# A change to a kernel

A Trainium2 kernel in Tile for eight cores. Each change is traced through the code before it is run; then its result is given, and at the end why.

## The inputs

From the reference program:

~~~python
kernel_name = 'mk_seq_preln_d1_jaxref_r8_53ecdb'
~~~

The reference program's inputs, by name, type and shape, before any split over the cores:

~~~text
L0_attn_input_states: bfloat16 [2, 512, 512]
L0_attn_in_proj_w: bfloat16 [18560, 512]
L0_attn_conv_w: bfloat16 [10240, 1, 4]
L0_attn_conv_b: bfloat16 [10240]
L0_attn_dt_bias: bfloat16 [128]
L0_attn_A_log: bfloat16 [128]
L0_attn_D: bfloat16 [128]
L0_attn_norm_w: bfloat16 [8192]
L0_attn_out_w: bfloat16 [512, 8192]
L0_ffn_w1: bfloat16 [1376, 512]
L0_ffn_w3: bfloat16 [1376, 512]
L0_ffn_w2: bfloat16 [512, 1376]
L0_ffn_lora_A1: bfloat16 [16, 512]
L0_ffn_lora_B1: bfloat16 [1376, 16]
L0_ffn_lora_A3: bfloat16 [16, 512]
L0_ffn_lora_B3: bfloat16 [1376, 16]
L0_ffn_lora_A2: bfloat16 [16, 1376]
L0_ffn_lora_B2: bfloat16 [512, 16]
~~~

## The kernel

This version passes the check below.

~~~python
import concourse.bass as bass
from concourse import mybir
from concourse.masks import make_identity
AF = mybir.ActivationFunctionType
ALU = mybir.AluOpType
BF = mybir.dt.bfloat16
F32 = mybir.dt.float32
GROUP = [list(range(8))]
ALL = ("core_a", "core_b", "hbm")
EPS = 1e-5
def input_shard_spec():
    return {
        "L0_attn_dt_bias": (ALL,),
        "L0_attn_A_log": (ALL,),
        "L0_attn_D": (ALL,),
        "L0_attn_norm_w": (ALL,),
        "L0_attn_out_w": (None, ALL),
    }
def kernel(tc, ins, outs):
    nc = tc.nc
    ins = {k: v[:] for k, v in ins.items()}
    V, S, G, PE, SY = nc.vector, nc.scalar, nc.gpsimd, nc.tensor, nc.sync
    x = ins["L0_attn_input_states"]
    w_in = ins["L0_attn_in_proj_w"]
    conv_w = ins["L0_attn_conv_w"]
    conv_b = ins["L0_attn_conv_b"]
    out = outs[0]
    pid = nc.partition_id()
    with (
        tc.sbuf_pool(name="const", bufs=1) as cp,
        tc.sbuf_pool(name="work", bufs=2) as wp,
        tc.psum_pool(name="psum", bufs=1) as pp,
    ):
        def one(name):
            return pp.tile([128, 512], F32, tag="one", bufs=4, name=name)
        def big(name):
            return pp.tile([128, 1024], F32, tag="big", bufs=2, name=name)
        S.preload_act_table_set("natural_log_exp_and_others")
        x_sb = cp.tile([128, 8, 512], BF, name="x_sb", tag="xp")
        xr = x.rearrange("b (a p) f -> p (b a) f", p=128)
        wdtT = cp.tile([128, 4, 16], BF, name="wdtT")
        wbcT = cp.tile([128, 4, 256], BF, name="wbcT")
        wxT = cp.tile([128, 4, 1024], BF, name="wxT", tag="wx")
        wgT = cp.tile([128, 4, 1024], BF, name="wgT", tag="wg")
        wdn = cp.tile([16, 512], BF, name="wdn")
        owT = cp.tile([128, 8, 512], BF, name="owT")
        cw = cp.tile([128, 10, 4], BF, name="cw")
        alog = cp.tile([128, 16], BF, name="alog")
        dtb = cp.tile([128, 16], BF, name="dtb")
        dsk = cp.tile([128, 16], BF, name="dsk")
        cbb = cp.tile([128, 10], BF, name="cbb")
        nw = cp.tile([128, 8], BF, name="nw")
        def load_x(q):
            SY.dma_start(out=x_sb[:, 2 * q:2 * q + 2, :], in_=xr[:, 2 * q:2 * q + 2, :])
        def load_wx(q):
            SY.dma_start_transpose(out=wxT[:, :, 512 * q:512 * q + 512],
                                   in_=w_in[bass.ds(8192 + pid * 1024 + 512 * q, 512), :])
        SY.dma_start(out=x_sb[:, 0, :], in_=xr[:, 0, :])
        SY.dma_start(out=x_sb[:, 1, :], in_=xr[:, 1, :])
        load_x(1)
        load_wx(0)
        load_x(2)
        load_x(3)
        load_wx(1)
        ident = cp.tile([128, 128], BF, name="ident")
        make_identity(nc, ident[:])
        ones = cp.tile([128, 128], BF, name="ones")
        V.memset(ones[:], 1.0)
        mhalf = cp.tile([128, 8], F32, name="mhalf")
        V.memset(mhalf[:], -0.5)
        epsc = cp.tile([128, 1], F32, name="epsc")
        V.memset(epsc[:], EPS)
        tri = cp.tile([128, 128], BF, name="tri")
        G.affine_select(out=tri[:], in_=ones[:], compare_op=ALU.is_ge, fill=0.0, base=0,
                        pattern=[[1, 128]], channel_multiplier=-1)
        tgt = cp.tile([128, 128], BF, name="tgt")
        G.affine_select(out=tgt[:], in_=ones[:], compare_op=ALU.is_gt, fill=0.0, base=0,
                        pattern=[[-1, 128]], channel_multiplier=1)
        G.dma_start(out=wdn[:], in_=w_in[bass.ds(18432 + pid * 16, 16), :])
        for hh in range(2):
            G.dma_start(out=cw[:, 8 + hh, :], in_=conv_w[bass.ds(8192 + 1024 * hh + pid * 128, 128), 0, :])
        G.dma_start(out=cw[:, 0:8, :],
                    in_=conv_w[bass.ds(pid * 1024, 1024), 0, :].rearrange("(j p) k -> p j k", p=128))
        G.dma_start(out=dtb[:], in_=ins["L0_attn_dt_bias"].unsqueeze(0).to_broadcast([128, 16]))
        G.dma_start(out=alog[:], in_=ins["L0_attn_A_log"].unsqueeze(0).to_broadcast([128, 16]))
        for q in range(2):
            SY.dma_start_transpose(out=wbcT[:, :, 128 * q:128 * q + 128],
                                   in_=w_in[bass.ds(16384 + 1024 * q + pid * 128, 128), :])
        SY.dma_start(out=cbb[:, 0:8], in_=conv_b[bass.ds(pid * 1024, 1024)].rearrange("(j p) -> p j", p=128))
        for hh in range(2):
            SY.dma_start(out=cbb[:, 8 + hh:9 + hh], in_=conv_b[bass.ds(8192 + 1024 * hh + pid * 128, 128)].unsqueeze(1))
        SY.dma_start(out=nw[:], in_=ins["L0_attn_norm_w"].rearrange("(j p) -> p j", p=128))
        SY.dma_start(out=dsk[:], in_=ins["L0_attn_D"].unsqueeze(0).to_broadcast([128, 16]))
        SY.dma_start_transpose(out=wgT[:], in_=w_in[bass.ds(pid * 1024, 1024), :])
        SY.dma_start_transpose(out=owT[:], in_=ins["L0_attn_out_w"])
        w1T = cp.tile([128, 4, 1376], BF, name="w1T")
        w3T = cp.tile([128, 4, 1376], BF, name="w3T")
        aT = cp.tile([128, 4, 64], BF, name="aT")
        a2T = cp.tile([128, 11, 16], BF, name="a2T")
        bnat = cp.tile([128, 11, 64], BF, name="bnat")
        b2nat = cp.tile([128, 4, 16], BF, name="b2nat")
        SEG = [[0, 1, 2, 3], [4, 5, 6], [7]]
        xown = [cp.tile([16 * len(sg), 512], BF, name=f"xown{z}") for z, sg in enumerate(SEG)]
        sel = cp.tile([128, 4, 64], BF, name="sel")
        def load_ffn_a():
            SY.dma_start_transpose(out=w1T[:], in_=ins["L0_ffn_w1"])
            SY.dma_start_transpose(out=w3T[:], in_=ins["L0_ffn_w3"])
            SY.dma_start_transpose(out=aT[:, :, 0:16], in_=ins["L0_ffn_lora_A1"])
            SY.dma_start_transpose(out=aT[:, :, 32:48], in_=ins["L0_ffn_lora_A3"])
            SY.dma_start_transpose(out=a2T[:, 0:10, :], in_=ins["L0_ffn_lora_A2"][:, 0:1280])
            SY.dma_start_transpose(out=a2T[:, 10:11, :], in_=ins["L0_ffn_lora_A2"][:, 1248:1376])
            G.memset(a2T[0:32, 10, :], 0.0)
        def load_ffn_b():
            w2T = cp.tile([128, 11, 512], BF, name="w2T", tag="w2")
            SY.dma_start_transpose(out=w2T[:, 0:10, :], in_=ins["L0_ffn_w2"][:, 0:1280])
            SY.dma_start_transpose(out=w2T[:, 10:11, :], in_=ins["L0_ffn_w2"][:, 1248:1376])
            G.memset(w2T[0:32, 10, :], 0.0)
            for c0, nm in ((0, "L0_ffn_lora_B1"), (32, "L0_ffn_lora_B3")):
                SY.dma_start(out=bnat[:, 0:10, c0:c0 + 16], in_=ins[nm][0:1280, :].rearrange("(t p) r -> p t r", p=128))
                SY.dma_start(out=bnat[:, 10, c0:c0 + 16], in_=ins[nm][1248:1376, :])
            SY.dma_start(out=b2nat[:], in_=ins["L0_ffn_lora_B2"].rearrange("(t p) r -> p t r", p=128))
            for z, sg in enumerate(SEG):
                for e, i in enumerate(sg):
                    b, c = divmod(i, 4)
                    SY.dma_start(out=xown[z][16 * e:16 * e + 16, :], in_=x[b, bass.ds(128 * c + pid * 16, 16), :])
            return w2T
        rx = cp.tile([128, 3, 2048], BF, name="rx", tag="w2")
        zero = cp.tile([128, 512], BF, name="zero", tag="mine0")
        V.memset(zero[:], 0.0)
        rx2 = cp.tile([128, 2048], BF, name="rx2", tag="part0")
        trix = rx[:, 0, :].rearrange("p (t h) -> p t h", h=16)
        diag = cp.tile([128, 24, 128], BF, name="diag")
        V.memset(aT[:], 0.0)
        V.memset(bnat[:], 0.0)
        G.memset(sel[:], 0.0)
        for c in range(4):
            G.tensor_copy(sel[:, c, 16 * c:16 * c + 16], ident[:, 0:16])
            for r in range(1, 8):
                G.tensor_tensor(sel[:, c, 16 * c:16 * c + 16], sel[:, c, 16 * c:16 * c + 16],
                                ident[:, 16 * r:16 * r + 16], ALU.add)
        cwf = cp.tile([128, 40], F32, name="cwf")
        cbf = cp.tile([128, 10], F32, name="cbf")
        nwf = cp.tile([128, 8], F32, name="nwf")
        xnT = cp.tile([128, 4, 1024], BF, name="xnT", tag="xnT")
        mv = cp.tile([128, 8, 2], F32, name="mv")
        rs = cp.tile([128, 8], F32, name="rs")
        def ln1(q):
            sl = slice(2 * q, 2 * q + 2)
            sts = []
            for i in (2 * q, 2 * q + 1):
                st = wp.tile([128, 6], F32, name="st")
                V.bn_stats(out=st[:], in_=x_sb[:, i, :])
                sts.append(st)
            for i, st in zip((2 * q, 2 * q + 1), sts):
                V.bn_aggr(out=mv[:, i, :], in_=st[:])
            S.activation(rs[:, sl], mv[:, sl, 1], AF.Ln, bias=epsc[:, 0:1])
            S.activation(rs[:, sl], rs[:, sl], AF.Exp, scale=-0.5)
        def ln1b(q):
            xn = wp.tile([128, 2, 512], BF, name="xn", tag="xdt")
            for z, i in enumerate((2 * q, 2 * q + 1)):
                V.tensor_scalar(xn[:, z, :], x_sb[:, i, :], mv[:, i, 0:1], rs[:, i:i + 1], ALU.subtract, ALU.mult)
            for z, i in enumerate((2 * q, 2 * q + 1)):
                pt = pp.tile([128, 1024], BF, tag="one", bufs=4, name="ptx")
                for k in range(4):
                    PE.transpose(pt[:, 128 * k:128 * k + 128], xn[:, z, 128 * k:128 * k + 128], ident[:])
                S.copy(xnT[:, :, 128 * i:128 * i + 128], pt[:, 0:512].rearrange("p (k t) -> p k t", k=4))
        E_ = mybir.EngineType
        region = tc.manual_schedule(engines={E_.PE, E_.DVE, E_.Activation, E_.Pool})
        region.__enter__()
        pre = [cp.tile([128, 10, 516], BF, name=f"pre{b}", tag=f"pre{b}") for b in range(2)]
        for b in range(2):
            V.memset(pre[b][:, :, 0:3], 0.0)
        G.tensor_copy(cwf[:], cw[:].rearrange("p j k -> p (j k)"))
        for j in range(32, 40):
            G.tensor_scalar(diag[:, j - 16, :], ident[:], cwf[:, j:j + 1], None, ALU.mult)
        G.tensor_copy(cbf[:], cbb[:])
        G.tensor_copy(nwf[:], nw[:])
        for j in range(8):
            for k in (2, 3):
                G.tensor_scalar(diag[:, 2 * j + k - 2, :], ident[:], cwf[:, 4 * j + k:4 * j + k + 1], None, ALU.mult)
        pw = one("pwarm")
        for i in range(13):
            PE.matmul(pw[:], ones[:], zero[:], start=True, stop=True)
        ln1(0)
        ln1(1)
        ln1b(0)
        ln1b(1)
        ptd = pp.tile([128, 1024], BF, tag="one", bufs=4, name="ptd")
        for k in range(4):
            PE.transpose(ptd[:, 16 * k:16 * k + 16], wdn[:, 128 * k:128 * k + 128], ident[0:16, 0:16])
        S.copy(wdtT[:].rearrange("p k h -> p (k h)"), ptd[:, 0:64])
        def proj(b, j, act=False):
            ps = one("pproj")
            for k in range(4):
                lhsT = wxT[:, k, 128 * j:128 * j + 128] if j < 8 else wbcT[:, k, 128 * (j - 8):128 * (j - 7)]
                PE.matmul(ps[:], lhsT, xnT[:, k, 512 * b:512 * b + 512], start=(k == 0), stop=(k == 3))
            if act:
                S.copy(pre[b][:, j, 3:515], ps[:])
            else:
                V.tensor_copy(pre[b][:, j, 3:515], ps[:])
        ln1(2)
        ln1(3)
        proj(0, 0)
        proj(0, 1)
        proj(0, 2)
        proj(0, 3)
        ln1b(2)
        ln1b(3)
        pdt = one("pdt")
        proj(0, 4, True)
        V.tensor_copy(trix, tri[:].unsqueeze(2).to_broadcast([128, 128, 16]))
        for i in range(8):
            for k in range(4):
                PE.matmul(pdt[:, 16 * i:16 * i + 16], xnT[:, k, 128 * i:128 * i + 128], wdtT[:, k, :],
                          start=(k == 0), stop=(k == 3))
        v = cp.tile([128, 8, 16], F32, name="v")
        na = cp.tile([128, 8, 16], F32, name="na")
        dt = cp.tile([128, 8, 16], F32, name="dt")
        dtbf = cp.tile([128, 8, 16], BF, name="dtbf")
        aexp = cp.tile([128, 16], F32, name="aexp")
        dA = cp.tile([128, 8, 16], F32, name="dA")
        dAh = cp.tile([128, 8, 16], BF, name="dAh")
        dAl = cp.tile([128, 8, 16], BF, name="dAl")
        S.activation(aexp[:], alog[:], AF.Exp)
        V.tensor_tensor(v[:], pdt[:, 0:128].rearrange("p (c h) -> p c h", c=8),
                        dtb[:].unsqueeze(1).to_broadcast([128, 8, 16]), ALU.add)
        V.scalar_tensor_tensor(na[:], v[:], -1.0, v[:], ALU.mult, ALU.min)
        S.activation(na[:], na[:], AF.Exp)
        S.activation(na[:], na[:], AF.Ln, bias=1.0)
        V.scalar_tensor_tensor(dt[:], v[:], 0.0, na[:], ALU.max, ALU.add)
        V.scalar_tensor_tensor(dA[:], dt[:], -1.0, aexp[:].unsqueeze(1).to_broadcast([128, 8, 16]),
                               ALU.mult, ALU.mult)
        V.tensor_copy(dAh[:], dA[:])
        dec = cp.tile([128, 3, 128], F32, name="dec")
        ecum = dec[:, 0, :].rearrange("p (c h) -> p c h", c=8)
        wst = cp.tile([128, 8, 16], BF, name="wst")
        cdec = cp.tile([128, 8, 16], BF, name="cdec")
        def decays():
            pcu = one("pcu")
            for m, lt in enumerate((tri, tgt, ones)):
                for z, d in enumerate((dAh, dAl)):
                    PE.matmul(pcu[:, 128 * m:128 * m + 128], lt[:], d[:].rearrange("p c h -> p (c h)"),
                              start=(z == 0), stop=(z == 1))
            S.activation(dec[:].rearrange("p m f -> p (m f)"), pcu[:, 0:384], AF.Exp)
        def decays2():
            V.tensor_tensor(wst[:], dec[:, 1, :].rearrange("p (c h) -> p c h", c=8), dt[:], ALU.mult)
            V.tensor_copy(cdec[:], dec[:, 2, :].rearrange("p (c h) -> p c h", c=8))
        L = cp.tile([128, 8, 16, 128], BF, name="L")
        Rs = {}
        def mk_R(c):
            R = (rx2[:] if c % 3 == 2 else rx[:, 1 + c % 3, :]).rearrange("p (t h) -> p t h", h=16)
            eng = G if c in (4, 7) else V
            eng.tensor_tensor(R, trix, dAh[:, c, :].unsqueeze(1).to_broadcast([128, 128, 16]), ALU.mult)
            Rs[c] = R
        def diff(c, q):
            R = Rs[c]
            pd = one("pd")
            PE.matmul(pd[:], tgt[:], R[:, 32 * q:32 * q + 32, :].rearrange("p t h -> p (t h)"),
                      start=True, stop=True)
            S.activation(L[:, c, :, 32 * q:32 * q + 32].rearrange("p h t -> p t h"),
                         pd[:].rearrange("p (t h) -> p t h", h=16), AF.Exp)
        bT = cp.tile([64, 11, 128], BF, name="bT")
        b2T = cp.tile([16, 512], BF, name="b2T")
        st_ = {}
        tc_ = {}
        def conv_t(b, j, pool=False):
            if j == 0:
                tc_[b] = cp.tile([128, 8, 512], BF, name=f"ct{b}", tag=("xp", "wx")[b])
            t1 = wp.tile([128, 512], BF, name="t1", tag="xw")
            if pool:
                G.tensor_scalar(t1[:], pre[b][:, j, 1:513], cwf[:, 4 * j + 1:4 * j + 2], None, ALU.mult)
            else:
                S.activation(t1[:], pre[b][:, j, 1:513], AF.Copy, scale=cwf[:, 4 * j + 1:4 * j + 2])
            V.tensor_scalar(tc_[b][:, j, :], pre[b][:, j, 0:512], cwf[:, 4 * j:4 * j + 1], cbf[:, j:j + 1],
                            ALU.mult, ALU.add)
            V.tensor_tensor(tc_[b][:, j, :], tc_[b][:, j, :], t1[:], ALU.add)
        def conv_bc(b):
            for m, nm in ((0, "BT"), (1, "CT")):
                t = cp.tile([128, 512], BF, name=f"{nm}{b}")
                ps = one("pbc")
                for k in range(4):
                    PE.matmul(ps[:], diag[:, 16 + 4 * m + k, :], pre[b][:, 8 + m, k:k + 512],
                              start=(k == 0), stop=(k == 3))
                S.activation(t[:], ps[:], AF.Silu, bias=cbf[:, 8 + m:9 + m])
                st_[nm, b] = t
        def bc2(b):
            bn = cp.tile([128, 4, 128], BF, name=f"Bn{b}")
            gm = cp.tile([128, 4, 128], BF, name=f"gm{b}")
            BT, CT = st_["BT", b], st_["CT", b]
            pt = pp.tile([128, 1024], BF, tag="one", bufs=4, name="ptb")
            for c in range(4):
                PE.transpose(pt[:, 128 * c:128 * c + 128], BT[:, 128 * c:128 * c + 128], ident[:])
            V.tensor_copy(bn[:].rearrange("p c n -> p (c n)"), pt[:, 0:512])
            pG = one("pG")
            for c in range(4):
                tsl = slice(128 * c, 128 * c + 128)
                PE.matmul(pG[:, tsl], BT[:, tsl], CT[:, tsl], start=True, stop=True)
            V.tensor_tensor(gm[:], pG[:].rearrange("p (c t) -> p c t", c=4),
                            tri[:].unsqueeze(1).to_broadcast([128, 4, 128]), ALU.mult)
            st_["Bn", b], st_["gm", b] = bn, gm
        def conv_x(i):
            b, c = divmod(i, 4)
            xt = wp.tile([128, 64, 16], BF, name="xt", bufs=2)
            for hf in range(2):
                ps = one("pcv")
                for jj in range(4):
                    j = 4 * hf + jj
                    o = ps[:, 128 * jj:128 * jj + 128]
                    PE.matmul(o, tc_[b][:, j, 128 * c:128 * c + 128], ident[:], start=(jj == 0), stop=False,
                              skip_group_check=True)
                    for k in (2, 3):
                        PE.matmul(o, pre[b][:, j, 128 * c + k:128 * c + k + 128], diag[:, 2 * j + k - 2, :],
                                  start=False, stop=(k == 3), skip_group_check=True)
                S.activation(xt[:, :, 8 * hf:8 * hf + 8].rearrange("p q h -> p h q"),
                             ps[:].rearrange("p (h q) -> p h q", h=8), AF.Silu)
            st_["xt", i] = xt
        def gate(i, hf):
            if hf == 0:
                st_["sg", i] = wp.tile([128, 1024], BF, name="sg", bufs=3)
            sg = st_["sg", i]
            ps = one("pg")
            for k in range(4):
                PE.matmul(ps[:], xnT[:, k, 128 * i:128 * i + 128], wgT[:, k, 512 * hf:512 * hf + 512],
                          start=(k == 0), stop=(k == 3))
            S.activation(sg[:, 512 * hf:512 * hf + 512], ps[:], AF.Silu)
        def hb(ap):
            return ap.unsqueeze(1).to_broadcast([128, 64, 16])
        def h3(ap):
            return ap.rearrange("p (h q) -> p h q", h=16)
        def prep_v(i):
            b, c = divmod(i, 4)
            V.tensor_tensor(L[:, i], L[:, i], st_["gm", b][:, c, :].unsqueeze(1).to_broadcast([128, 16, 128]),
                            ALU.mult)
            xdt = wp.tile([128, 64, 16], BF, name="xdt")
            V.tensor_tensor(xdt[:], st_["xt", i][:], hb(dtbf[:, i, :]), ALU.mult)
            st_["xdt", i] = xdt
        def prep_g(i):
            xt = st_["xt", i]
            if i % 4 < 3:
                xw = wp.tile([128, 64, 16], BF, name="xw")
                (V if i == 0 else G).tensor_tensor(xw[:], xt[:], hb(wst[:, i, :]), ALU.mult)
                st_["xw", i] = xw
            xd = wp.tile([128, 16, 64], BF, name="xd")
            G.tensor_tensor(xd[:], xt[:].rearrange("p q h -> p h q"),
                            dsk[:].unsqueeze(2).to_broadcast([128, 16, 64]), ALU.mult)
            st_["xd", i] = xd
        def core_pe(i):
            b, c = divmod(i, 4)
            tsl = slice(128 * c, 128 * c + 128)
            if c > 0:
                if c < 3:
                    st_["sn", i] = wp.tile([128, 1024], BF, name="sn")
                    G.tensor_tensor(h3(st_["sn", i][:]), h3(st_["S", b][:]),
                                    cdec[:, i, :].unsqueeze(2).to_broadcast([128, 16, 64]), ALU.mult)
                pi = big("pi")
                for hf in range(2):
                    PE.matmul(pi[:, 512 * hf:512 * hf + 512], st_["CT", b][:, tsl],
                              st_["S", b][:, 512 * hf:512 * hf + 512], start=True, stop=True)
                z = wp.tile([128, 1024], BF, name="z", bufs=1)
                V.tensor_tensor(h3(z[:]), h3(pi[:]), ecum[:, i, :].unsqueeze(2).to_broadcast([128, 16, 64]), ALU.mult)
                st_["z", i] = z
            py = big("py")
            M, xdt = L[:, i], st_["xdt", i]
            for h in range(16):
                PE.matmul(py[:, 64 * h:64 * h + 64], M[:, h, :], xdt[:, :, h], start=True, stop=True)
            xd = st_["xd", i][:].rearrange("p h q -> p (h q)")
            if c > 0:
                V.tensor_tensor(st_["z", i][:], st_["z", i][:], xd, ALU.add)
                xd = st_["z", i][:]
            y = L[:, i, 0:8, :].rearrange("p h t -> p (h t)")
            V.tensor_tensor(y, py[:], xd, ALU.add)
            V.tensor_tensor(y, y, st_["sg", i][:], ALU.mult)
            st_["g", i] = y
            if c < 3:
                sn = st_["sn", i] if c > 0 else wp.tile([128, 1024], BF, name="sn")
                for hf in range(2):
                    ps = one("pst")
                    PE.matmul(ps[:], st_["Bn", b][:, c, :],
                              st_["xw", i][:, :, 8 * hf:8 * hf + 8].rearrange("p q h -> p h q"),
                              start=True, stop=True)
                    hs = slice(512 * hf, 512 * hf + 512)
                    if c > 0:
                        V.tensor_tensor(sn[:, hs], ps[:], sn[:, hs], ALU.add)
                    else:
                        S.copy(sn[:, hs], ps[:])
                st_["S", b] = sn
        def tr_g(i):
            g = st_["g", i]
            ss = wp.tile([128, 2], F32, name="ss")
            pt = pp.tile([128, 1024], BF, tag="one", bufs=4, name="ptg")
            for j in range(8):
                PE.transpose(pt[:, 128 * j:128 * j + 128], g[:, 128 * j:128 * j + 128], ident[:])
            gT = L[:, i, 8:16, :].rearrange("p h t -> p (h t)")
            S.copy(gT, pt[:])
            S.activation(st_["sg", i][:], g, AF.Square, accum_out=ss[:, 0:1])
            V.tensor_scalar(ss[:, 1:2], ss[:, 0:1], 1.0 / 1024, EPS, ALU.mult, ALU.add)
            G.tensor_tensor(ss[:, 1:2], ss[:, 1:2], mhalf[:, 0:1], ALU.pow)
            st_["gT", i], st_["ss", i] = gT, ss
        def outproj(i):
            b, c = divmod(i, 4)
            gT, ss = st_["gT", i], st_["ss", i]
            po = one("po")
            for j in range(8):
                PE.matmul(po[:], gT[:, 128 * j:128 * j + 128], owT[:, j, :], start=(j == 0), stop=(j == 7))
            if i == 4:
                part[1] = cp.tile([128, 4, 512], BF, name="part1", tag="xp")
            S.activation(part[b][:, c, :], po[:], AF.Copy, scale=ss[:, 1:2])
        part = [cp.tile([128, 4, 512], BF, name="part0", tag="part0"), None]
        recv, every = {}, {}
        mine = [cp.tile([16 * len(sg), 512], BF, name=f"mine{z}", tag=f"mine{z}") for z, sg in enumerate(SEG)]
        def exchange(z):
            b, n = SEG[z][0] // 4, len(SEG[z])
            c0 = SEG[z][0] % 4
            if z == 0:
                st_["recv"] = cp.tile([128, 8, 512], BF, name="recv", tag="pre0")
            recv[z] = st_["recv"][:, SEG[z][0]:SEG[z][0] + n, :]
            with tc.collective(replica_groups=GROUP, shared_outs=[recv[z]], sems=1) as cc:
                (rsem,) = cc.sems
                inc = cc.remote_dma_broadcast_einops(recv[z], part[b][:, c0:c0 + n, :], remote_sem=rsem,
                                                     rearrange="R (S a) c f -> S (R a) c f", sizes={"S": 8})
                cc.wait_inc(rsem, inc, acquire=[recv[z]])
        def lora_prep():
            pt = pp.tile([128, 1024], BF, tag="one", bufs=4, name="ptl")
            for t in range(8):
                PE.transpose(pt[0:64, 128 * t:128 * t + 128], bnat[:, t, :], ident[:])
            V.tensor_copy(bT[:, 0:8, :].rearrange("p t f -> p (t f)"), pt[0:64, :])
            pt = pp.tile([128, 1024], BF, tag="one", bufs=4, name="ptl")
            for t in range(3):
                PE.transpose(pt[0:64, 128 * t:128 * t + 128], bnat[:, 8 + t, :], ident[:])
            for t in range(4):
                PE.transpose(pt[0:16, 384 + 128 * t:512 + 128 * t], b2nat[:, t, :], ident[:])
            V.tensor_copy(bT[:, 8:11, :].rearrange("p t f -> p (t f)"), pt[0:64, 0:384])
            V.tensor_scalar(b2T[:], pt[0:16, 384:896], 2.0, None, ALU.mult)
        def ffn_a1(z):
            n = len(SEG[z])
            N = 16 * n
            ps = one("pr")
            PE.matmul(ps[0:N, :], ident[0:N, 0:N], xown[z][:], start=True, stop=False)
            for c in range(n):
                PE.matmul(ps[0:N, :], sel[:, c, 0:N], recv[z][:, c, :], start=False, stop=(c == n - 1))
            x1 = wp.tile([N, 512], F32, name="x1")
            st = wp.tile([N, 6], F32, name="st2")
            m2 = wp.tile([N, 4], F32, name="m2")
            V.bn_stats(out=st[:], in_=ps[0:N, :])
            V.bn_aggr(out=m2[:, 0:2], in_=st[:])
            V.tensor_scalar(m2[:, 2:3], m2[:, 1:2], EPS, None, ALU.add)
            G.tensor_tensor(m2[:, 3:4], m2[:, 2:3], mhalf[0:N, 0:1], ALU.pow)
            S.copy(x1[:], ps[0:N, :])
            xn = wp.tile([N, 512], BF, name="xn2", bufs=1)
            V.tensor_scalar(xn[:], ps[0:N, :], m2[:, 0:1], m2[:, 3:4], ALU.subtract, ALU.mult)
            st_["xn2", z], st_["x1", z] = xn, x1
        def ffn_a2(z):
            N = 16 * len(SEG[z])
            xn = st_["xn2", z]
            pt = pp.tile([128, 1024], BF, tag="one", bufs=4, name="pt2")
            for k in range(4):
                PE.transpose(pt[:, N * k:N * k + N], xn[:, 128 * k:128 * k + 128], ident[0:N, 0:N])
            xT = wp.tile([128, 4, N], BF, name="xT2")
            st_["xT", z] = xT
            V.tensor_copy(xT[:].rearrange("p k t -> p (k t)"), pt[:, 0:4 * N])
        def ffn_low(z):
            N = 16 * len(SEG[z])
            xT = st_["xT", z]
            pl = one("pl")
            for k in range(4):
                PE.matmul(pl[0:64, 0:N], aT[:, k, :], xT[:, k, :], start=(k == 0), stop=(k == 3))
            low = wp.tile([64, N], BF, name="low")
            V.tensor_scalar(low[:], pl[0:64, 0:N], 2.0, None, ALU.mult)
            st_["low", z] = low
            st_["gT2", z] = wp.tile([128, 11, N], BF, name="gT2")
        def ffn_h(z, g0, g1):
            N = 16 * len(SEG[z])
            xT, low, gT = st_["xT", z], st_["low", z], st_["gT2", z]
            n = g1 - g0
            ph = {}
            for nm, wT, r0 in (("h1", w1T, 0), ("h3", w3T, 32)):
                ph[nm] = one("p" + nm)
                for t in range(g0, g1):
                    f0 = 128 * t if t < 10 else 1248
                    o = ph[nm][:, N * (t - g0):N * (t - g0) + N]
                    for k in range(4):
                        PE.matmul(o, wT[:, k, f0:f0 + 128], xT[:, k, :], start=(k == 0 and t == g0), stop=False,
                                  skip_group_check=True)
                for t in range(g0, g1):
                    o = ph[nm][:, N * (t - g0):N * (t - g0) + N]
                    PE.matmul(o, bT[r0:r0 + 16, t, :], low[r0:r0 + 16, :], start=False, stop=True,
                              skip_group_check=True)
            sl = wp.tile([128, 8 * N], BF, name="sl", bufs=1)
            S.activation(sl[:, 0:n * N], ph["h1"][:, 0:n * N], AF.Silu)
            V.tensor_tensor(gT[:, g0:g1, :].rearrange("p t f -> p (t f)"), ph["h3"][:, 0:n * N],
                            sl[:, 0:n * N], ALU.mult)
        def ffn_w2(z, g0, g1):
            N = 16 * len(SEG[z])
            gT = st_["gT2", z]
            if g0 == 0:
                st_["pb", z] = one("p2")
            pb = st_["pb", z]
            pl2 = pb[0:16, 4 * N:5 * N]
            for t in range(g0, g1):
                for k in range(4):
                    PE.matmul(pb[:, N * k:N * k + N], w2T[:, t, 128 * k:128 * k + 128], gT[:, t, :],
                              start=(t == 0 and k == 0), stop=False, skip_group_check=True)
                PE.matmul(pl2, a2T[:, t, :], gT[:, t, :], start=False, stop=(t == 10), skip_group_check=True)
        def ffn_out(z):
            N = 16 * len(SEG[z])
            pb, x1 = st_["pb", z], st_["x1", z]
            low2 = wp.tile([16, N], BF, name="low2")
            V.tensor_copy(low2[:], pb[0:16, 4 * N:5 * N])
            for k in range(4):
                PE.matmul(pb[:, N * k:N * k + N], b2T[:, 128 * k:128 * k + 128], low2[:], start=False, stop=True,
                          skip_group_check=True)
            yT = wp.tile([128, 4 * N], BF, name="yT", tag="sl", bufs=1)
            V.tensor_copy(yT[:], pb[:, 0:4 * N])
            pt = pp.tile([128, 1024], BF, tag="one", bufs=4, name="pto")
            for k in range(4):
                PE.transpose(pt[0:N, 128 * k:128 * k + 128], yT[:, N * k:N * k + N], ident[:])
            V.tensor_tensor(mine[z][:], pt[0:N, 0:512], x1[:], ALU.add)
        def gather(z):
            N = 16 * len(SEG[z])
            every[z] = cp.tile([N, 8, 512], BF, name=f"every{z}", tag=("wg", "wx", "xnT")[z])
            with tc.collective(replica_groups=GROUP, shared_outs=[every[z][:]], sems=1) as cc:
                (rsem,) = cc.sems
                inc = cc.remote_dma_broadcast_einops(every[z][:], mine[z][:], remote_sem=rsem,
                                                     repeat="R p f -> S p R f")
                cc.wait_inc(rsem, inc, acquire=[every[z][:]])
            for e, i in enumerate(SEG[z]):
                b, c = divmod(i, 4)
                SY.dma_start(out=out[b, 128 * c:128 * c + 128, :].rearrange("(r a) f -> a r f", r=8),
                             in_=every[z][16 * e:16 * e + 16, :, :])
        mk_R(0)
        proj(0, 5, True)
        proj(0, 6, True)
        proj(0, 7)
        V.tensor_tensor(dAl[:], dA[:], dAh[:], ALU.subtract)
        mk_R(1)
        order = [(0, j) for j in (8, 9)] + [(1, j) for j in range(10)]
        ts = [(0, j) for j in range(8)]
        conv_t(*ts.pop(0), pool=True)
        conv_t(*ts.pop(0), pool=True)
        for c in range(8):
            for q in range(4):
                diff(c, q)
                if q % 2 == 1 and order:
                    b, j = order.pop(0)
                    proj(b, j, act=(c >= 3 and q == 1))
                if q == 2 and ts and c >= 1:
                    conv_t(*ts.pop(0), pool=(c not in (3, 5)))
            if c + 3 < 8:
                mk_R(c + 3)
            if c == 0:
                decays()
                mk_R(2)
                V.tensor_copy(dtbf[:], dt[:])
            if c == 1:
                decays2()
            if c >= 4:
                for j in (2 * c - 8, 2 * c - 7):
                    V.tensor_scalar(owT[:, j, :], owT[:, j, :], nwf[:, j:j + 1], None, ALU.mult)
        while ts:
            conv_t(*ts.pop(0))
        region.__exit__(None, None, None)
        load_ffn_a()
        w2T = load_ffn_b()
        conv_bc(0)
        conv_x(0)
        bc2(0)
        gate(0, 0)
        prep_g(0)
        prep_v(0)
        gate(0, 1)
        for i in range(8):
            core_pe(i)
            if i < 7:
                if i == 2:
                    conv_bc(1)
                conv_x(i + 1)
                if i == 2:
                    bc2(1)
                prep_g(i + 1)
                prep_v(i + 1)
                gate(i + 1, 0)
                if i < 2:
                    for j in range(4 * i, 4 * i + 4):
                        conv_t(1, j)
                tr_g(i)
                if i == 5:
                    ffn_a2(0)
                gate(i + 1, 1)
                outproj(i)
                if i == 3:
                    exchange(0)
                    lora_prep()
                if i == 4:
                    ffn_a1(0)
                if i == 5:
                    ffn_low(0)
                if i == 6:
                    exchange(1)
            else:
                tail = tc.manual_schedule(engines={E_.PE})
                tail.__enter__()
                ffn_h(0, 0, 8)
                tr_g(i)
                ffn_h(0, 8, 11)
                ffn_a1(1)
                outproj(i)
                exchange(2)
        ffn_w2(0, 0, 11)
        ffn_a2(1)
        ffn_low(1)
        ffn_out(0)
        gather(0)
        ffn_h(1, 0, 6)
        ffn_h(1, 6, 11)
        ffn_a1(2)
        ffn_w2(1, 0, 11)
        ffn_out(1)
        gather(1)
        ffn_a2(2)
        ffn_low(2)
        ffn_h(2, 0, 6)
        ffn_h(2, 6, 11)
        ffn_w2(2, 0, 6)
        ffn_w2(2, 6, 11)
        ffn_out(2)
        gather(2)
        tail.__exit__(None, None, None)
~~~

## The check

Each version is built for the chip and then run in the instruction-level simulator with its race detector on. The run must end, and the outputs must be finite and agree with the reference within bounds. A version can fail by a data race, a semaphore race, a deadlock, NaN or inf, wrong values, a read of memory that it has not written, or a refusal by the build. The simulator fills memory that was never written with NaN and refuses most reads of bytes that still belong to an earlier tile. Tile gives a tile its slot at its first write; tiles of one tag take their slots in the order in which the code first writes them, while other ready work may be reordered; a deadlock over slots is found when the kernel is built. The race detector takes semaphore waits and drains, with what follows from them, as order. Queue order serves between TensorE's matmuls and transposes, except in the row-tile case below; on another engine it does not order a compute instruction's write after an earlier compute instruction's read, whatever the distance. It also counts as data races, when nothing orders them, two engines on one PSUM bank and 32-partition quadrant, reads included; two matmuls from different row tiles of one tiling mode into one bank and quadrant; and two Pool instructions in which different Q7 cores both read or both write the same 16 partitions, the cores being counted from each operand's start partition. A wait on an engine's compute instruction covers its earlier compute instructions. Most reads of SBUF or PSUM bytes last written under another tensor's name are refused, padding included.

## Change 1, to the kernel above

~~~diff
--- before.py
+++ after.py
@@ -132,12 +132,6 @@
         diag = cp.tile([128, 24, 128], BF, name="diag")
         V.memset(aT[:], 0.0)
         V.memset(bnat[:], 0.0)
-        G.memset(sel[:], 0.0)
-        for c in range(4):
-            G.tensor_copy(sel[:, c, 16 * c:16 * c + 16], ident[:, 0:16])
-            for r in range(1, 8):
-                G.tensor_tensor(sel[:, c, 16 * c:16 * c + 16], sel[:, c, 16 * c:16 * c + 16],
-                                ident[:, 16 * r:16 * r + 16], ALU.add)
         cwf = cp.tile([128, 40], F32, name="cwf")
         cbf = cp.tile([128, 10], F32, name="cbf")
         nwf = cp.tile([128, 8], F32, name="nwf")
@@ -438,7 +432,7 @@
             PE.matmul(ps[0:N, :], ident[0:N, 0:N], xown[z][:], start=True, stop=False)
             for c in range(n):
                 PE.matmul(ps[0:N, :], sel[:, c, 0:N], recv[z][:, c, :], start=False, stop=(c == n - 1))
-            x1 = wp.tile([N, 512], F32, name="x1")
+            x1 = wp.tile([N, 512], F32, name="x1", bufs=3)
             st = wp.tile([N, 6], F32, name="st2")
             m2 = wp.tile([N, 4], F32, name="m2")
             V.bn_stats(out=st[:], in_=ps[0:N, :])
@@ -500,7 +494,9 @@
                 for k in range(4):
                     PE.matmul(pb[:, N * k:N * k + N], w2T[:, t, 128 * k:128 * k + 128], gT[:, t, :],
                               start=(t == 0 and k == 0), stop=False, skip_group_check=True)
-                PE.matmul(pl2, a2T[:, t, :], gT[:, t, :], start=False, stop=(t == 10), skip_group_check=True)
+            if g1 == 11:
+                for t in range(11):
+                    PE.matmul(pl2, a2T[:, t, :], gT[:, t, :], start=False, stop=(t == 10), skip_group_check=True)
         def ffn_out(z):
             N = 16 * len(SEG[z])
             pb, x1 = st_["pb", z], st_["x1", z]
@@ -535,15 +531,13 @@
         mk_R(1)
         order = [(0, j) for j in (8, 9)] + [(1, j) for j in range(10)]
         ts = [(0, j) for j in range(8)]
-        conv_t(*ts.pop(0), pool=True)
-        conv_t(*ts.pop(0), pool=True)
         for c in range(8):
             for q in range(4):
                 diff(c, q)
                 if q % 2 == 1 and order:
                     b, j = order.pop(0)
                     proj(b, j, act=(c >= 3 and q == 1))
-                if q == 2 and ts and c >= 1:
+                if ts and ((q == 2 and c >= 1) or (q == 0 and c in (2, 5))):
                     conv_t(*ts.pop(0), pool=(c not in (3, 5)))
             if c + 3 < 8:
                 mk_R(c + 3)
@@ -561,6 +555,12 @@
         region.__exit__(None, None, None)
         load_ffn_a()
         w2T = load_ffn_b()
+        G.memset(sel[:], 0.0)
+        G.tensor_copy(sel[:, 0, 0:16], ident[:, 0:16])
+        for r in range(1, 8):
+            G.tensor_tensor(sel[:, 0, 0:16], sel[:, 0, 0:16], ident[:, 16 * r:16 * r + 16], ALU.add)
+        for c in range(1, 4):
+            G.tensor_copy(sel[:, c, 16 * c:16 * c + 16], sel[:, 0, 0:16])
         conv_bc(0)
         conv_x(0)
         bc2(0)
@@ -568,7 +568,7 @@
         prep_g(0)
         prep_v(0)
         gate(0, 1)
-        for i in range(8):
+        for i in range(7):
             core_pe(i)
             if i < 7:
                 if i == 2:
@@ -596,32 +596,31 @@
                     ffn_low(0)
                 if i == 6:
                     exchange(1)
-            else:
-                tail = tc.manual_schedule(engines={E_.PE})
-                tail.__enter__()
-                ffn_h(0, 0, 8)
-                tr_g(i)
-                ffn_h(0, 8, 11)
-                ffn_a1(1)
-                outproj(i)
-                exchange(2)
-        ffn_w2(0, 0, 11)
+        tail = tc.manual_schedule(engines={E_.PE, E_.DVE, E_.Activation})
+        tail.__enter__()
+        core_pe(7)
+        ffn_h(0, 0, 8)
+        tr_g(7)
+        ffn_a1(1)
+        outproj(7)
+        exchange(2)
         ffn_a2(1)
         ffn_low(1)
+        ffn_h(0, 8, 11)
+        ffn_h(1, 0, 6)
+        ffn_a1(2)
+        ffn_h(1, 6, 11)
+        ffn_w2(0, 0, 11)
         ffn_out(0)
         gather(0)
-        ffn_h(1, 0, 6)
-        ffn_h(1, 6, 11)
-        ffn_a1(2)
-        ffn_w2(1, 0, 11)
-        ffn_out(1)
-        gather(1)
         ffn_a2(2)
         ffn_low(2)
         ffn_h(2, 0, 6)
         ffn_h(2, 6, 11)
-        ffn_w2(2, 0, 6)
-        ffn_w2(2, 6, 11)
+        ffn_w2(1, 0, 11)
+        ffn_w2(2, 0, 11)
+        ffn_out(1)
+        gather(1)
         ffn_out(2)
         gather(2)
         tail.__exit__(None, None, None)
~~~

### Trace

1. The hunks in order:
   - `sel` build: dropped from the prologue (Pool, `sel` 512 B).
   - `x1`: `bufs=3` (work pool).
   - `ffn_w2`: the `pl2` matmuls move behind the main loop, under `g1 == 11` (one bank, tag "one").
   - Region 1: two leading `conv_t` removed, pop condition widened (tags "xw", "xp").
   - `sel`: rebuilt after `load_ffn_b`, with three copies of block 0.
   - `range(7)`: chunk 7 is now written out in the tail.
   - Tail: manual on PE, DVE and Activation, with the FFN calls reordered (tags "one", `xT2`, `low`, `gT2`, `xn2`, "sl", `x1`).

2. Who writes `sel` before its first read? The reader is `sel[:, c, 0:N]` in `ffn_a1(0)`, at i == 4, later in the code than `G.memset(sel[:], 0.0)`. The memset covers all 4x64 columns. Block 0 becomes the sum of `ident[:, 16r:16r+16]` for r = 0..7, and `G.tensor_copy(sel[:, c, 16c:16c+16], sel[:, 0, 0:16])` puts that sum at 16, 32 and 48 for c = 1..3. The old loop gave the same numbers. The Pool chain reads its own output, and the Trainium skill's GPSIMD page says consecutive Pool instructions are no barrier between Q7 cores. Here every operand starts at partition 0, so each core rereads only its own partitions, and the tile dependencies are tracked besides. Bf16 0/1 sums are exact.

3. Does the third `x1` slot fit? Const pool in bytes, rounding to 32:
   - Tags "xp", "wx", "wg", "xnT" and `owT`: 5x8192 = 40960.
   - `w1T` and `w3T` 22016; `L` 32768; `pre0` and `pre1` 20672; "w2" 12288; "part0" 4096; `diag` 6144.
   - `wdtT`, `wbcT`, `wdn` 3200; small loads 256; masks and constants 1088.
   - `aT`, `a2T`, `bnat`, `b2nat` 2400; `xown` 3072; `sel` 512; three `mine` 3072.
   - `cwf`, `cbf`, `nwf`, `mv`, `rs` 352; dt group 2880; `dec`, `wst`, `cdec` 2048; `bT`, `b2T` 3840; B/C tiles 8192.
   - Sum: 169856.

   Work pool: "xdt", "xw", `xt`, `xd`, `sn` 5x4096 = 20480; `sg` 6144; `z` 2048; `x1` 3x2048 = 6144; `gT2` 2816; `xn2`, `xT2`, "sl" 3072; `low`, `low2` 512; `st`, `ss`, `st2`, `m2` 256. Sum: 41472. Total 211328 against about 208 KiB (about 212,800), leaving about 1,500. It fits, narrowly.

4. Does `pl2` accumulate correctly when moved? For z = 0, N = 64: the main outputs take columns 0:256 and `pl2` takes columns 256:320, partitions 0:16. Only t = 0, k = 0 has `start`. The Trainium skill's PSUM page says that such a matmul clears the written bits of the whole bank on the quadrants written; its output spans 128 partitions, so all four. Later k = 1..3 and the first `pl2` matmul find clear bits and overwrite; `pl2` t = 1..10 adds. No other matmul touches columns 256:320, so the move alters only order. All three calls now run 0 to 11, hence `pl2` runs once per z. For z = 2, N = 16, `pl2` is 64:80; same reasoning.

5. Region 1 pops, with `ts` holding 8: c=1 gives j=0 at q=2; c=2 gives j=1 (q=0) and j=2; c=3 j=3; c=4 j=4; c=5 j=5 (q=0) and j=6; c=6 j=7. All eight run, and `while ts` is empty. `conv_t(0,0)` takes "xp" from `x_sb`, whose last readers are in `ln1b(3)`, earlier. `pre[0]` columns 0..7 are written by the `proj(0, j)` calls before the loop. t1 needs two "xw" slots: at c=2 q=0 the second, at q=2 the first again, freed by the earlier DVE add. At c=3 and c=5 the writer is Activation, which reads `cwf` as an SBUF scale; legal. Pool's `mk_R(4)` follows j=0's t1 in code and waits only for earlier diffs of R(1). No cycle.

6. Can the in-order tail lock on "one" (4 banks)? `ffn_h(0,0,8)` takes two, freed by its Silu and multiply. `tr_g(7)`, `ffn_a1(1)`, `outproj(7)`, `ffn_a2(1)`, `ffn_low(1)` take one each, all freed by instructions before the next call. `ffn_h` calls take pairs. `ffn_w2(0)` holds one until `ffn_out(0)`, which needs one more. At the end `ffn_w2(1)` and `ffn_w2(2)` hold two; `ffn_out(1)` adds `pto`, then `ffn_out(2)` adds its own: never above four. `core_pe(7)` uses the two "big" slots for `pi` and `py`; c = 3 builds no `sn` or `pst`.

7. SBUF slots in the new order:
   - `x1`: `ffn_a1(2)` now precedes `ffn_out(0)`, so three are live at once. Two slots would make Activation's copy wait for a read behind it; `bufs=3` supplies the third.
   - `xT2` and `low`: z=0 and z=1 live together until `ffn_h(0,8,11)`; z=2's are first written in `ffn_a2(2)` and `ffn_low(2)`, later.
   - `gT2`: z=0 ends at `ffn_w2(0)`; z=2 is first written in `ffn_h(2,0,6)`, after it; z=1 keeps the other slot.
   - `xn2` (one slot): z=1 is read in `ffn_a2(1)`, before `ffn_a1(2)` writes.
   - "sl" (one slot): `yT` of z=0 is read by the PE transposes of `ffn_out(0)`, before `ffn_h(2,0,6)` writes `sl`. The two last `yT` alternate with their transposes.

   Each release precedes its taker in code.

8. Does a collective meet a stale or busy buffer? The order is still exchange(2), gather(0), gather(1), gather(2). `ffn_a1(2)` stands after exchange(2) and its `wait_inc`. `every0` reuses "wg", `every1` "wx", `every2` "xnT"; their last readers are in `gate(7,*)` and `conv_x(7)`, at i = 6. `mine[z]` is written by `ffn_out(z)` just before `gather(z)`.

9. Do DVE and Activation in code order wait backwards? In `ffn_a1`, DVE writes `m2`, Pool does pow, then DVE writes `xn`; Pool's inputs come only from earlier lines. In `tr_g(7)`, Activation's square feeds DVE, then Pool, then `outproj(7)`'s scale. `core_pe(7)` needs `sg`, `xdt` and `xd` of chunk 7, all issued at i = 6. Every edge runs forward. `x1`'s copy and `xn` read one PSUM bank from two engines; tracked by bank.

10. Nothing found fails. The riskiest access is `ffn_a1(2)`'s write of `x1` while z=0 and z=1 are unread, closed by `x1 = wp.tile([N, 512], F32, name="x1", bufs=3)`; the about 1,500 spare bytes are the remaining thin margin. The forecast is that the version passes.

Verdict before the run: it passes the check (chance of passing: 84 in 100).

### Result

The version passed the check.

## Why change 1 passed

A near version deadlocked:

~~~text
concourse.bass_interp.DeadlockException: Deadlock detected!
Tile x1_1892 (needed by I-1899, InstTensorCopy from kernel.py::442) is waiting for a slot of tag 'x1' (without tag= or offset=, a tile's tag is its name) of pool 'work' (bufs=2); all of that tag's slots are held by x1_1380, x1_1750.
If the tiles on a line above must be live at the same time, raise bufs= for their tag or give some of them another tag.
Core 0, ins I-1901, InstTensorScalarPtr from kernel.py::444 deadlocked waiting for instruction I-1899, InstTensorCopy from kernel.py::442 to complete in instruction I-1901
[cut]
~~~

From that version to this one:

~~~diff
--- before.py
+++ after.py
@@ -433,5 +433,5 @@
             for c in range(n):
                 PE.matmul(ps[0:N, :], sel[:, c, 0:N], recv[z][:, c, :], start=False, stop=(c == n - 1))
-            x1 = wp.tile([N, 512], F32, name="x1")
+            x1 = wp.tile([N, 512], F32, name="x1", bufs=3)
             st = wp.tile([N, 6], F32, name="st2")
             m2 = wp.tile([N, 4], F32, name="m2")
~~~

The weak point is the life of `x1`. The new tail runs `ffn_a1(1)` and `ffn_a1(2)` before `ffn_out(0)`. `ffn_out(z)` is the last reader of that chain's `x1`, in `V.tensor_tensor(mine[z][:], pt[0:N, 0:512], x1[:], ALU.add)`. So three `x1` tiles are live when `S.copy(x1[:], ps[0:N, :])` of the third chain runs. The line `x1 = wp.tile([N, 512], F32, name="x1", bufs=3)` gives each a slot.

The near version differs only there and takes the pool's `bufs=2`. Its message names the tag 'x1', both slots held by x1_1380 and x1_1750, and the copy I-1899 waiting for a third. Those two are the tiles of chains 0 and 1: only `ffn_a1` makes an `x1`, one per call, and it is called three times. The tail holds DVE and Activation in code order, so the DVE add in `ffn_out(0)` that would free a slot stands behind the DVE `tensor_scalar` I-1901, the `xn` line of `ffn_a1(2)`, which waits for I-1899. The wait closes on itself.

The deciding rule, that a slot frees only after its tile's last access, comes from the code order and the message. In the kernel before the change `ffn_out(0)` preceded `ffn_a1(2)`, so two slots sufficed.

On a chip. No chip run of this version is shown, and a pass in the simulator leaves that open.

The trace in hindsight. The forecast was right, and step 7 decided it: it named three live `x1` tiles and the `bufs=3` line. The near version's deadlock confirms that count.

Step 5 is right in "Pool's `mk_R(4)` follows j=0's t1 in code". At c=1 the pop stands at q=2, and `mk_R(c + 3)` follows the q loop, so the order is right, but its "waits only for earlier diffs of R(1)" omits the `dAh` and `trix` inputs, both written earlier; nothing changes.

Step 9's "all issued at i = 6" holds for `xdt` and `xd`, and for `sg` through both `gate(7, *)` calls.

Step 3's sum of 211328 bytes was no more than an estimate of the builder's layout; the pass settles that the third slot fits.

To carry over. When a tail held in code order on several engines moves a later chain's first write ahead of an earlier chain's last read, count the live tiles of each tag at that write against its `bufs`.
